# A change to a kernel

A Trainium2 kernel in raw Bass. Each change is traced through the code before it is run; then its result is given, and at the end why.

## The inputs

From the reference program:

~~~python
kernel_name = 'mk_adj_preln_d4_adj_r2_9f3f6d'
~~~

The reference program's inputs, by name, type and shape:

~~~text
x: float32 [8, 1024, 64]
adj: float32 [1024, 1024]
L0_gnn_H: float32 [1024, 64]
L0_gnn_W: float32 [64, 64]
L0_gnn_W_ind: float32 [64, 64]
L0_gnn_a_node: float32 [64]
L0_gnn_a_gn: float32 [64]
L0_gnn_a_ge: float32 [64]
L0_gnn_fcW: float32 [64, 128]
L0_gnn_fcb: float32 [128]
L0_gnn_av: float32 [128]
L1_gnn_W: float32 [64, 64]
L1_gnn_a: float32 [128]
L2_gnn_net_params: float32 [8192]
L3_gnn_Wh: float32 [8, 64, 128]
L3_gnn_bh: float32 [8, 128]
L3_gnn_W_out: float32 [1024, 64]
L3_gnn_b_out: float32 [64]
~~~

## The kernel

This version passes the check below. Parts that the changes do not touch are left out, as marked.

~~~python
from contextlib import ExitStack, contextmanager
import concourse.bass as bass
from concourse import mybir
ALU = mybir.AluOpType
ACT = mybir.ActivationFunctionType
F32 = mybir.dt.float32
F32R = mybir.dt.float32r
BF16 = mybir.dt.bfloat16
AX = mybir.AxisListType.X
P = 128
B, N, F = 8, 1024, 64
NT = N // P
HALF = N // 2
QUARTER = N // 4
HEADS, HID = 8, 128
NEG = -2.0 ** 53
# ... lines 17 to 20 left out
    def __init__(self, eng, sem, base=0):
        self.eng, self.sem, self.base, self.n = eng, sem, base, 0
# ... lines 23 to 28 left out
    before = nc.snapshot_sems()
# ... lines 30 to 34 left out
def layer_norm(nc, m, name, g):
    with ExitStack() as ctx:
# ... lines 37 to 39 left out
        sq = ctx.enter_context(nc.sbuf_tensor(name + "_sq", [P, rows, F], F32))
# ... lines 41 to 49 left out
        cleared = nc.alloc_semaphore(name + "_cleared")
# ... lines 51 to 95 left out
def last_attention(nc, m, w, d, x_saved):
# ... lines 97 to 102 left out
    RING = 4
    with ExitStack() as ctx:
        def sb(n, shape, dt=F32):
            return ctx.enter_context(nc.sbuf_tensor(f"{name}_{n}", shape, dt))
        def sem(n):
            return nc.alloc_semaphore(f"{name}_{n}")
        wh_t, wz, wo, bias, weights_t = w.wh_t, w.wz, w.wo, w.bias, w.weights_t
# ... lines 110 to 116 left out
        row_sum = sb("row_sum", [P, 2, NT])
# ... lines 118 to 144 left out
        weights_loaded = sem("weights_loaded")
# ... lines 146 to 424 left out
        def _(dve):
            def split_rows(n, part):
                dve.wait_ge(x_hi_ready, 2 * n + part + 1)
                cols = slice(part * HALF, (part + 1) * HALF)
# ... lines 429 to 443 left out
            def mask_tile(i):
# ... lines 445 to 448 left out
                if g < HEAD_UNITS:
                    mask, scale = m.mask[:, t, :], m.row_scale[:, t, g // HEADS:g // HEADS + 1]
                else:
                    b = g - HEAD_UNITS
                    dve.wait_ge(mask_built, b * NT + t + 1)
                    mask, scale = masks[:, t % 4, :], row_flag[:, b, t:t + 1]
# ... lines 455 to 508 left out
        def _(act):
            def round_rows(n, part):
                act.wait_ge(x_turned, 2 * n + part + 1)
                act.copy(xs[:, n % 2, part * HALF:(part + 1) * HALF],
                         m.ps_low[:, prep_bank(n, part), :]).then_inc(x_hi_ready, 1)
# ... lines 514 to 545 left out
            def final_activate(g):
# ... lines 547 to 553 left out
                for t in range(NT):
                    cols = slice(t * F, (t + 1) * F)
                    act.activation(hidden[:, cols], m.ps_low[:, 0, cols], ACT.Relu,
                                   scale=inv_high[:, g % 2, t:t + 1])
                    ins = act.activation(share[:, cols], m.ps_low[:, 0, cols], ACT.Identity,
                                         scale=inv_low[:, g % 2, t:t + 1])
# ... lines 560 to 576 left out
            def take_rows(b):
                act.wait_ge(rows_turned, b + 1)
                act.copy(m.h[:, :, b, :].rearrange("p (h c) f -> p h c f", h=2),
                         m.ps_low[:, 1, :].rearrange("p (c h f) -> p h c f", h=2, f=F)).then_inc(rows_back, 1)
# ... lines 581 to 679 left out
def project(nc, m, ctx, name, weight, width, dests):
    turned = ctx.enter_context(nc.sbuf_tensor(name + "_turned", [P, B // 2, N], F32))
# ... lines 682 to 729 left out
        self.nc, self.ctx, self.name, self.clear, self.loads = nc, ctx, name, [], []
# ... lines 731 to 737 left out
        for row, col, src in parts:
# ... lines 739 to 749 left out
    g.member_rows = g.buffer("member_rows", [P, NT, F])
    g.member_cols = g.buffer("member_cols", [P, N])
# ... lines 752 to 774 left out
    g.weights_t = g.buffer("weights_t", [P, 2, N // 32, NT, 32])
# ... lines 776 to 786 left out
def graph_layer(nc, m, g):
    QB = B // 2
    with ExitStack() as ctx:
        def sb(n, shape, dt=F32):
            return ctx.enter_context(nc.sbuf_tensor(f"gl_{n}", shape, dt))
        def sem(n):
            return nc.alloc_semaphore(f"gl_{n}")
        mean, var = sb("mean", [P, QB, NT, 2]), sb("var", [P, QB, NT, 2])
        sq = sb("sq", [P, 2, NT, 2, F])
        turned = sb("turned", [P, 2, N])
# ... lines 797 to 804 left out
        counts = sb("counts", [B, N])
        cleared, weights_loaded = sem("cleared"), sem("weights_loaded")
# ... lines 807 to 810 left out
        projected, rounded, parted = (
            [sem(f"projected{r}") for r in range(2)], [sem(f"rounded{r}") for r in range(2)],
            [sem(f"parted{r}") for r in range(2)])
        mixed, mix_bent = sem("mixed"), sem("mix_bent")
# ... lines 815 to 818 left out
        counted, counts_taken, counts_turned, marked = (
            sem("counted"), sem("counts_taken"), sem("counts_turned"), sem("marked"))
        block = ctx.enter_context(nc.Block())
        def pair(q):
            return slice(2 * q, 2 * q + 2)
        def half(k):
            return slice(k * HALF, (k + 1) * HALF)
        def tiles(k):
            return slice(4 * k, 4 * k + 4)
        def project_bank(r):
            return m.ps_score[:, 1 - r, :].rearrange("p (t c) -> p t c", c=P)
        def mix_bank(q, k):
            return m.ps_low[:, q % 2 * 2 + k, :]
# ... lines 832 to 843 left out
        def _(pe):
# ... lines 845 to 899 left out
            def count(j):
                pe.wait_ge(lives_ready, j + 1)
                for k in range(2):
                    ins = pe.matmul(m.ps_score[0:B, 0, half(k)], lives[:, j, :], m.adj_t[:, j, half(k)],
                                    start=(j == 0), stop=(j == NT - 1))
                if j == NT - 1:
                    ins.then_inc(counted, 1)
# ... lines 907 to 937 left out
        def _(act):
            def square(q):
                act.wait_ge(centred, q + 1)
                act.activation(sq[:, q % 2, :, :, :], m.h[:, :, pair(q), :], ACT.Square).then_inc(squared, 1)
            def root(q):
                act.wait_ge(var_ready, q + 1)
                act.activation(var[:, q, :, :], var[:, q, :, :], ACT.Sqrt).then_inc(std_ready, 1)
            def copy_turned(q):
                act.wait_ge(x_turned, q + 1)
                if q >= 2:
                    act.wait_ge(projected[0], 2 * (q - 1))
                act.copy(turned[:, q % 2, :], m.ps_score[:, 0, :]).then_inc(x_copied, 1)
# ... lines 950 to 997 left out
        def _(dve):
            link = Chain(dve, step)
            def centre(q):
                x, h, mu = m.x[:, :, pair(q), :], m.h[:, :, pair(q), :], mean[:, q, :, :]
                link(dve.tensor_reduce(mu, x, AX, ALU.add))
                link(dve.tensor_scalar(mu, mu, 1.0 / F, None, ALU.mult))
                dve.tensor_tensor(h, x, mu.unsqueeze(3).to_broadcast([P, NT, 2, F]), ALU.subtract)\
                   .then_inc(centred, 1)
            def spread(q):
# ... lines 1007 to 1010 left out
            def finish(q):
                s, h = var[:, q, :, :], m.h[:, :, pair(q), :]
                dve.wait_ge(std_ready, q + 1)
                link(dve.reciprocal(s, s))
                dve.wait_ge(centred, q + 1)
                dve.scalar_tensor_tensor(out=h, in0=h, scalar=0.0,
                                         in1=s.unsqueeze(3).to_broadcast([P, NT, 2, F]),
                                         op0=ALU.max, op1=ALU.mult).then_inc(normed, 1)
# ... lines 1019 to 1109 left out
def graph_attention_layer(nc, m, g):
    name = "gat"
    TILES = B * NT
    Q = 32
    NB = N // Q
    RING = 4
    STRETCH = (0, 6, 12, 18, 25, NB)
    with ExitStack() as ctx:
        def sb(n, shape, dt=F32):
            return ctx.enter_context(nc.sbuf_tensor(f"{name}_{n}", shape, dt))
        def sem(n):
            return nc.alloc_semaphore(f"{name}_{n}")
# ... lines 1122 to 1155 left out
        weights_t = sb("weights_t", [P, 2, NB, NT, Q])
# ... lines 1157 to 1161 left out
        row_sum = sb("row_sum", [P, 2, NT])
# ... lines 1163 to 1234 left out
        def _(pe):
            def add_row(i):
# ... lines 1237 to 1240 left out
                for half in range(2):
                    cols = slice(half * HALF, (half + 1) * HALF)
# ... lines 1243 to 1245 left out
            def open_banks(i):
                if i >= 2:
                    pe.wait_ge(masked_ready, i - 1)
                for half in range(2):
                    cols = slice(half * HALF, (half + 1) * HALF)
# ... lines 1251 to 1299 left out
        def _(dve):
            def mask_tile(i):
                u, t = i // NT, i % NT
                if by_pool(i):
                    dve.wait_ge(bent, i + 1)
                    dve.wait_ge(mask_raised, i + 1 - rowed(i))
                    mask = raised[:, t // 2, :]
                else:
                    dve.wait_ge(scores_ready, rowed(i))
                    mask = m.mask[:, t, :]
# ... lines 1310 to 1351 left out
        def _(act):
# ... lines 1353 to 1381 left out
            act.copy(e2_turned[:], m.ps_low[0:B * NT, 0, 0:P]).then_inc(e2_taken, 1)
# ... lines 1383 to 1385 left out
            act.copy(e2_parts[:], e2_flat[:]).then_inc(e2_hi, 1)
# ... lines 1387 to 1399 left out
        def _(pool):
# ... lines 1401 to 1417 left out
            for u in range(B + 2):
                if 1 <= u < B:
                    for t in range(1, NT, 2):
                        raise_mask(u * NT + t)
                if u >= 2:
# ... lines 1423 to 1462 stand in the diff
            return slice(k * HALF, (k + 1) * HALF)
        def tiles(k):
            return slice(4 * k, 4 * k + 4)
        def project_bank(k, lo, hi):
            return m.ps_low[:, 2 * k:2 * k + 2, :].rearrange("p a (c n) -> p (a c) n", n=2 * P)[:, :, lo:hi]
        def value_part(part, q, k):
# ... lines 1469 to 1489 stand in the diff
                pool.memset(c[:], 0.0).then_inc(cleared, 1)
            pool.memset(m.ident[:], 0.0).then_inc(pool_step, 1)
            pool.wait_ge(pool_step, 1)
            pool.affine_select(out=m.ident[:], in_=m.ident[:], compare_op=ALU.not_equal, fill=1.0,
                               base=0, pattern=[[-1, P]], channel_multiplier=1).then_inc(built, 1)
            pool.memset(an_w[:], 0.0).then_inc(built, 1)
            pool.memset(hyp.upper[:], 1.0).then_inc(pool_step, 1)
# ... lines 1497 to 1500 left out
            pool.wait_ge(weights_loaded, 16 * len(g.loads))
            pool.tensor_scalar(edge_mask[:], g.member_cols[:], 0.0, NEG, ALU.is_le, ALU.mult).then_inc(built, 1)
            pool.tensor_scalar(g.member_rows[:], g.member_rows[:], 0.0, NEG, ALU.is_le, ALU.mult)
            pool.wait_ge(built, 3)
            pool.tensor_scalar(g.member_cols[:], g.member_cols[:], 0.0, None, ALU.is_gt)
            for k in range(2):
# ... lines 1507 to 1559 stand in the diff
                for t in range(NT):
                    ins = pe.transpose(m.ps_score[:, 0, t * P:(t + 1) * P],
                                       scores[:, q % 2, t * P:(t + 1) * P], m.ident[:])
# ... lines 1563 to 1574 stand in the diff
            pe.matmul(m.ps_low[:, 0, 0:F], rows, vecs[:, 0:1].to_broadcast([F, F]), start=True, stop=True)
            pe.matmul(m.ps_low[:, 0, F:F + 1], rows, vecs[:, 1:2], start=True, stop=True)
            pe.matmul(m.ps_low[:, 0, P:P + F], vecs[:, 2:3].to_broadcast([F, P]), m.ident[0:F, 0:F],
                      start=True, stop=True).then_inc(folded, 1)
            pe.wait_ge(placed, 1)
            for q in range(QB):
# ... lines 1581 to 1600 stand in the diff
        def _(act):
            def square(q):
# ... lines 1603 to 1609 stand in the diff
                act.activation(var[:, q, :, :], var[:, q, :, :], ACT.Sqrt).then_inc(std_ready, 1)
# ... lines 1611 to 1628 stand in the diff
                    act.wait_ge(w_turned, q - 1)
                act.copy(scores[:, q % 2, :], m.ps_score[:, 1, :]).then_inc(taken, 1)
            def exp_scores(q):
                act.wait_ge(masked, q + 1)
                act.activation(scores[:, q % 2, :], scores[:, q % 2, :], ACT.Exp, scale=-1.0,
                               bias=neg_max[:, q:q + 1], accum_out=row_sum[:, q:q + 1]).then_inc(exp_ready, 1)
            def copy_weights(q):
                act.wait_ge(w_turned, q + 1)
                if q >= 2:
                    act.wait_ge(summed, q - 1)
# ... lines 1639 to 1664 stand in the diff
            def centre(q):
                x, h, mu = m.x[:, :, pair(q), :], m.h[:, :, pair(q), :], mean[:, q, :, :]
                dve.wait_ge(x_loaded[q], 16)
                link(dve.tensor_reduce(mu, x, AX, ALU.add))
                link(dve.tensor_scalar(mu, mu, 1.0 / F, None, ALU.mult))
                dve.tensor_tensor(h, x, mu.unsqueeze(3).to_broadcast([P, NT, 2, F]), ALU.subtract)\
                   .then_inc(centred, 1)
# ... lines 1672 to 1678 stand in the diff
                dve.wait_ge(std_ready, q + 1)
                link(dve.reciprocal(s, s))
                dve.wait_ge(centred, q + 1)
# ... lines 1682 to 1692 stand in the diff
                link(dve.scalar_tensor_tensor(out=s, in0=s, scalar=0.2, in1=s, op0=ALU.mult, op1=ALU.max))
                if q == 0:
                    dve.wait_ge(built, 3)
                dve.tensor_tensor_reduce(s, s, edge_mask[:], -1.0, HUGE, ALU.add, ALU.min,
                                         neg_max[:, q:q + 1]).then_inc(masked, 1)
            def take_gate(q):
                dve.wait_ge(gated, q + 1)
                dve.tensor_copy(hyp.gate[:, :, pair(q)],
                                m.ps_score[:, 0, 0:2 * NT].rearrange("p (t b) -> p t b", b=2)).then_inc(gate_taken, 1)
            def scale(q):
# ... lines 1703 to 1715 stand in the diff
            dve.wait_ge(built, 2)
            for k in range(2):
                rows = slice(k * F, (k + 1) * F)
# ... lines 1719 to 1743 stand in the diff
    fc_w = g.fc_w[:].rearrange("p (k f) -> p k f", k=2)
    with ExitStack() as part:
        def psb(n, shape, dt=F32):
            return part.enter_context(nc.sbuf_tensor(f"table_{n}", shape, dt))
        def sem(n):
            return nc.alloc_semaphore(f"table_{n}")
        elus = psb("elus", [P, B, F])
        elus_t = psb("elus_t", [F, B, P])
        hidden = psb("hidden", [P, B, P])
        pick_hi = psb("pick_hi", [P, B * F + 18], F32R)
        pick_all = psb("pick_all", [P, B * F + 18])
# ... lines 1755 to 1769 stand in the diff
        rank, members = hyp.rank, g.member_cols
        def mix_bank(t):
# ... lines 1772 to 1800 stand in the diff
                if t >= 2:
                    pe.wait_ge(divided, t - 1)
                for j in range(NT):
                    for part in (hyp.v_hi, hyp.v_lo):
                        ins = pe.matmul(mix_bank(t), m.adj_t[:, j, t * P:(t + 1) * P], part[:, j, :],
                                        start=(j == 0 and part is hyp.v_hi),
                                        stop=(j == NT - 1 and part is hyp.v_lo))
                ins.then_inc(mixed, 1)
            mix(0)
            pe.wait_ge(elued, 1)
# ... lines 1811 to 1821 stand in the diff
                pe.matmul(m.ps_low[:, 2 + half, :], fc_w[0:F, 0, :],
                          elus_t[:, 4 * half:4 * half + 4, :].rearrange("p b e -> p (b e)"),
                          start=True, stop=True).then_inc(hidden_ready, 1)
            mix(2)
            pe.wait_ge(tanh_ready, 2)
            for b in range(B):
# ... lines 1828 to 1852 stand in the diff
            dve.tensor_scalar(neg_all[:], flat, -1.0, None, ALU.mult).then_inc(collected, 1)
            dve.tensor_scalar(pick_all[:, 0:B * F], flat, 1.0, None, ALU.add)
            dve.memset(pick_all[:, B * F + 16:], 1.0)
            link(dve.tensor_tensor(options[:], hyp.edge_rows[:],
                                   hyp.edge_vec[:].unsqueeze(1).to_broadcast([P, B, F]), ALU.mult))
            dve.tensor_reduce(pick_all[:, B * F + B:B * F + 2 * B], options[:], AX, ALU.add)
# ... lines 1859 to 1895 stand in the diff
    with ExitStack() as ctx:
        def sb(n, shape, dt=F32):
            return ctx.enter_context(nc.sbuf_tensor(f"{name}_{n}", shape, dt))
        hyp = Mem()
        hyp.upper = sb("upper", [F, 2, EN])
        hyp.edge_vec = sb("edge_vec", [P, F])
        hyp.edge_rows = sb("edge_rows", [P, B, F])
        hyp.slots = sb("slots", [P, 1])
        hyp.linked = linked = sb("linked", [P, NT])
        hyp.rank = rank = sb("rank", [P, N])
        hyp.slots_int = slots_int = sb("slots_int", [P, 1], mybir.dt.int32)
        hyp.picks = picks = sb("picks", [P, B * F + 18], F32R)
        hyp.picks_neg = picks_neg = sb("picks_neg", [P, B * F], F32R)
        hyp.ident_r = ident_r = sb("ident_r", [P, P], F32R)
        hyp.best = best = sb("best", [P, NT, B])
        hyp.gate = gate = sb("gate", [P, NT, B])
        hyp.neighbours = neighbours = sb("neighbours", [P, NT, B, F])
# ... lines 1913 to 1917 left out
        hyp.v_hi, hyp.v_lo = split(nc, late, name + "_v", [P, NT, B * F])
        hypergraph_edges(nc, m, g, d, hyp)
        hyp.h1_hi, hyp.h1_lo = h1_hi, h1_lo = split(nc, late, name + "_h1", [P, NT, B * F])
        hypergraph_table(nc, m, g, hyp)
        with ExitStack() as part:
            def psb(n, shape, dt=F32):
                return part.enter_context(nc.sbuf_tensor(f"{name}_{n}", shape, dt))
            def sem(n):
                return nc.alloc_semaphore(f"{name}_{n}")
            pick = psb("pick", [P, N], F32R)
            beta = psb("beta", [P, NT, B])
            coef = psb("coef", [P, NT, B])
            diff = m.marks[:].rearrange("p (a n) -> p a n", a=2)
            blend_exp = psb("blend_exp", [P, 2, B * F])
            share = psb("share", [P, 4, B * F])
# ... lines 1933 to 1939 stand in the diff
                sem("beta_asked"), sem("coef_asked"), sem("beta_exped"), sem("coef_exped"))
            diff_ready, blend_ready, blend_exped, share_ready, share_added = (
# ... lines 1942 to 1956 left out
            def _(pe):
                with pe.Fori(0, slot_count(pe)) as k:
# ... lines 1959 to 1963 left out
                    def row_pair(t):
                        pe.wait_ge(rows_taken, k * NT + max(t + 1, 3))
                        row, away = row_banks(t)
                        cols = slice(t * P, (t + 1) * P)
# ... lines 1968 to 1983 left out
            def _(act):
                with act.Fori(0, slot_count(act)) as k:
                    act.wait_ge(beta_asked, k + 1)
                    act.activation(beta[:], beta[:], ACT.Exp, scale=-1.0).then_inc(beta_exped, 1)
# ... lines 1988 to 1991 left out
                        act.activation(blend_exp[:, t % 2, :], row_banks(t)[0], ACT.Exp,
                                       bias=minus_one[:, 0:1]).then_inc(blend_exped, 1)
# ... lines 1994 to 2001 stand in the diff
                    pool.nop().then_inc(coef_seen, 1)
                    pool.tensor_copy(pool_coef[:], coef[:]).then_inc(coef_taken, 1)
                    pool.wait_ge(coef_taken, k + 2)
                    for t in range(NT):
                        pool.wait_ge(share_ready, k * NT + t + 1)
                        s = share[:, t % 4, :]
                        pool.tensor_tensor(by_batch(s), by_batch(s), along(pool_coef, t), ALU.mult)\
                            .then_inc(scaled, 1)
                        pool.wait_ge(scaled, k * NT + t + 1)
# ... lines 2011 to 2013 left out
            def _(dve):
# ... lines 2015 to 2017 left out
                dve.nop().then_inc(rows_taken, 3)
                dve.nop().then_inc(coef_taken, 1)
                steps = 6
                dve.tensor_scalar(pick[:], rank[:], 0.0, None, ALU.is_equal).then_inc(picked, 1)
                dve.wait_ge(picked, 1)
                with dve.Fori(0, slot_count(dve)) as k:
# ... lines 2024 to 2028 left out
                    dve.scalar_tensor_tensor(out=coef[:], in0=coef[:], scalar=0.0,
                                             in1=linked[:].unsqueeze(2).to_broadcast([P, NT, B]),
                                             op0=ALU.min, op1=ALU.mult).then_inc(coef_asked, 1)
# ... lines 2032 to 2034 left out
                    def scale_away(t):
# ... lines 2036 to 2038 left out
                        dve.tensor_tensor(by_batch(diff[:, t % 2, :]), by_batch(row_banks(t)[1]),
                                          along(beta, t), ALU.mult).then_inc(diff_ready, 1)
                    def add_share(t):
# ... lines 2042 to 2048 left out
                        dve.nop().then_inc(rows_taken, 1)
# ... lines 2050 to 2068 left out
def mix_pair(nc, m, name, neighbours, coef_sum, fc_w, fc_b, av):
    with ExitStack() as ctx:
        def sb(n, shape, dt=F32):
            return ctx.enter_context(nc.sbuf_tensor(f"{name}_{n}", shape, dt))
        def sem(n):
            return nc.alloc_semaphore(f"{name}_{n}")
        turned = sb("pair_t", [P, 2, 2, N])
# ... lines 2076 to 2080 left out
        hid, tanhed, parted, scored, exped = (
# ... lines 2082 to 2085 left out
        def _(pe):
# ... lines 2087 to 2107 left out
            for b in range(B):
                q = b // 2
                for s in range(2):
# ... lines 2111 to 2114 left out
                    for half in range(2):
                        cols = slice(half * HALF, (half + 1) * HALF)
# ... lines 2117 to 2137 left out
        def _(dve):
# ... lines 2139 to 2144 left out
            def copy_turned(q, i):
                s, half = i // 2, i % 2
                dve.wait_ge(turned_out, 4 * q + i + 1)
                if q >= 2:
                    dve.wait_ge(hid, 4 * q - 4)
                dve.tensor_copy(turned[:, q % 2, s, half * HALF:(half + 1) * HALF],
                                m.ps_turn[:, half, :]).then_inc(turned_in, 1)
# ... lines 2152 to 2175 left out
def four_layers(nc, d):
    with ExitStack() as ctx:
        m = Mem()
        def sb(n, shape, dt=F32):
            return ctx.enter_context(nc.sbuf_tensor(n, shape, dt))
        m.x = sb("x_sb", [P, NT, B, F])
        m.h = sb("h_sb", [P, NT, B, F])
        m.mask = sb("adj_mask", [P, NT, N], BF16)
        m.deg_inv = sb("deg_inv", [P, NT])
        m.ident = sb("ident", [P, P])
        m.row_scale = sb("row_scale", [P, NT, B])
        m.marks = sb("marks", [P, N])
        m.ps_score = ctx.enter_context(nc.psum_tensor("ps_score", [P, 2, N], F32))
        m.ps_low = ctx.enter_context(nc.psum_tensor("ps_low", [P, 4, HALF], F32))
# ... lines 2190 to 2239 left out
~~~

## The check

Each version is built for the chip and then run in the instruction-level simulator with its race detector on. The run must end, and the outputs must be finite and agree with the reference within bounds. A version can fail by a data race, a semaphore race, a deadlock, NaN or inf, wrong values, a read of memory that it has not written, or a refusal by the build. The simulator fills memory that was never written with NaN and refuses most reads of bytes that still belong to an earlier tile. The race detector takes semaphore waits and drains, with what follows from them, as order. Queue order serves between TensorE's matmuls and transposes, except in the row-tile case below; on another engine it does not order a compute instruction's write after an earlier compute instruction's read, whatever the distance. It also counts as data races, when nothing orders them, two engines on one PSUM bank and 32-partition quadrant, reads included; two matmuls from different row tiles of one tiling mode into one bank and quadrant; and two Pool instructions in which different Q7 cores both read or both write the same 16 partitions, the cores being counted from each operand's start partition. A wait on an engine's compute instruction covers its earlier compute instructions. Most reads of SBUF or PSUM bytes last written under another tensor's name are refused, padding included.

## Change 1, to the kernel above

~~~diff
--- before.py
+++ after.py
@@ -1423,40 +1423,46 @@
                     add_rows(u - 2)
 def hypergraph_edges(nc, m, g, d, hyp):
     QB = B // 2
-    RING = 4
     w, w_t, vecs = g.w, g.w_t, g.vecs
     with ExitStack() as ctx:
         def sb(n, shape, dt=F32):
             return ctx.enter_context(nc.sbuf_tensor(f"edge_{n}", shape, dt))
         def sem(n):
             return nc.alloc_semaphore(f"edge_{n}")
-        adj_ring = hyp.neighbours[:].rearrange("p (r t) b f -> p r (t b f)", r=RING)
+        adj_low = hyp.neighbours[:].rearrange("p (r t) b f -> p r (t b f)", r=NT // 2)
+        adj_high = sb("adj_high", [P, NT // 2, N])
         edge_mask = sb("mask", [P, N])
         an_w = sb("an_w", [P, P])
         sel = sb("sel", [P, 2, P])
         mean, var = sb("mean", [P, QB, NT, 2]), sb("var", [P, QB, NT, 2])
-        sq = [m.marks, sb("sq", [P, N])]
         turned = sb("turned", [P, 2, N])
         scores = sb("scores", [P, 2, N])
         weights_t = sb("weights_t", [P, 2, NT, P])
+        sq = [m.marks[:], weights_t[:, 1, :, :].rearrange("p t e -> p (t e)")]
+        ones = sb("ones", [F, P])
+        counts = sb("counts", [P, NT])
+        total = m.marks
         neg_max, row_sum = sb("neg_max", [P, QB]), sb("row_sum", [P, QB])
         pair_rows = sb("pair_rows", [P, QB, P])
         x_loaded = [sem(f"x_loaded{q}") for q in range(QB)]
         cleared, weights_loaded = sem("cleared"), sem("weights_loaded")
-        adj_loaded = [sem(f"adj_loaded{r}") for r in range(RING)]
+        adj_loaded = [sem(f"adj_loaded{t}") for t in range(NT)]
         pool_step, built = sem("pool_step"), sem("built")
-        adj_masked, adj_turned, adj_copied, adj_summed = (
-            sem("adj_masked"), sem("adj_turned"), sem("adj_copied"), sem("adj_summed"))
+        adj_turned, adj_copied = sem("adj_turned"), sem("adj_copied")
+        counted, filled = sem("counted"), sem("filled")
         step, folded, placed = sem("step"), sem("folded"), sem("placed")
         centred, squared, var_ready, std_ready = (
             sem("centred"), sem("squared"), sem("var_ready"), sem("std_ready"))
         normed, x_turned, x_copied = sem("normed"), sem("x_turned"), sem("x_copied")
         projected, rounded, parted = sem("projected"), sem("rounded"), sem("parted")
+        rows_taken = sem("rows_taken")
         gated, gate_taken = sem("gated"), sem("gate_taken")
         spread, taken, masked, exp_ready = sem("spread"), sem("taken"), sem("masked"), sem("exp_ready")
         w_turned, w_copied, summed, scaled = sem("w_turned"), sem("w_copied"), sem("summed"), sem("scaled")
         doubled = sem("doubled")
         block = ctx.enter_context(nc.Block())
+        def adj(t):
+            return adj_low[:, t, :] if t < NT // 2 else adj_high[:, t - NT // 2, :]
         def pair(q):
             return slice(2 * q, 2 * q + 2)
         def half(k):
@@ -1469,21 +1475,17 @@
             return part[:, tiles(k), q * P:(q + 1) * P]
         @block.sync
         def _(sp):
-            def load_adj(t):
-                if t >= RING:
-                    sp.wait_ge(adj_turned, t - RING + 1)
-                    sp.wait_ge(adj_masked, t - RING + 1)
-                    sp.wait_ge(adj_summed, t - RING + 1)
-                sp.dma_start(adj_ring[:, t % RING, :], d["adj"][t * P:(t + 1) * P, :])\
-                  .then_inc(adj_loaded[t % RING], 16)
-            for q in range(QB):
-                sp.dma_start(m.x[:, :, pair(q), :], d["x"][:, :, pair(q), :]).then_inc(x_loaded[q], 16)
-                if q == 0:
-                    sp.wait_ge(cleared, len(g.clear))
-                    for place, src in g.loads:
-                        sp.dma_start(place, src).then_inc(weights_loaded, 16)
-            for t in range(NT):
-                load_adj(t)
+            sp.dma_start(m.x[:, :, pair(0), :], d["x"][:, :, pair(0), :]).then_inc(x_loaded[0], 16)
+            sp.dma_start(m.x[:, :, pair(1), :], d["x"][:, :, pair(1), :]).then_inc(x_loaded[1], 16)
+            sp.wait_ge(cleared, len(g.clear))
+            for place, src in g.loads:
+                sp.dma_start(place, src).then_inc(weights_loaded, 16)
+            sp.dma_start(adj(0), d["adj"][0:P, :]).then_inc(adj_loaded[0], 16)
+            sp.dma_start(m.x[:, :, pair(2), :], d["x"][:, :, pair(2), :]).then_inc(x_loaded[2], 16)
+            sp.dma_start(adj(1), d["adj"][P:2 * P, :]).then_inc(adj_loaded[1], 16)
+            sp.dma_start(m.x[:, :, pair(3), :], d["x"][:, :, pair(3), :]).then_inc(x_loaded[3], 16)
+            for t in range(2, NT):
+                sp.dma_start(adj(t), d["adj"][t * P:(t + 1) * P, :]).then_inc(adj_loaded[t], 16)
         @block.gpsimd
         def _(pool):
             for c in g.clear:
@@ -1507,53 +1509,52 @@
                 for c in range(2):
                     ins = pool.tensor_copy(sel[:, k, c * F:(c + 1) * F], m.ident[:, k * F:(k + 1) * F])
             ins.then_inc(built, 1)
-            for t in range(NT):
-                pool.wait_ge(adj_loaded[t % RING], 16 * (t // RING + 1))
-                pool.tensor_scalar(m.mask[:, t, :], adj_ring[:, t % RING, :], 0.0, NEG, ALU.is_le, ALU.mult)\
-                    .then_inc(adj_masked, 1)
         @block.tensor
         def _(pe):
             def turn(q):
                 pe.wait_ge(normed, q + 1)
+                if q:
+                    pe.wait_ge(gate_taken, q)
                 if q >= 2:
-                    pe.wait_ge(scaled, q - 1)
-                elif q:
-                    pe.wait_ge(gate_taken, q)
+                    pe.wait_ge(w_copied, q - 1)
                 for t in range(NT):
                     ins = pe.transpose(m.ps_score[:, 0, t * P:(t + 1) * P],
                                        m.h[:, t, pair(q), :].rearrange("p a f -> p (a f)"), m.ident[:])
                 ins.then_inc(x_turned, 1)
             def turn_adj(t):
-                pe.wait_ge(adj_loaded[t % RING], 16 * (t // RING + 1))
+                pe.wait_ge(adj_loaded[t], 16)
                 if t:
                     pe.wait_ge(adj_copied, t)
                 if t % 2:
                     pe.wait_ge(taken, t // 2 + 1)
                 for j in range(NT):
                     ins = pe.transpose(m.ps_score[:, 1, j * P:(j + 1) * P],
-                                       adj_ring[:, t % RING, j * P:(j + 1) * P], m.ident[:])
+                                       adj(t)[:, j * P:(j + 1) * P], m.ident[:])
                 ins.then_inc(adj_turned, 1)
             def project(q):
                 pe.wait_ge(x_copied, q + 1)
                 if q:
                     pe.wait_ge(parted, 2 * q)
+                    pe.wait_ge(rows_taken, 2 * q)
+                if q >= 2:
+                    pe.wait_ge(scaled, q - 1)
                 for t in range(NT):
                     c = t % 2 * 2 * P
                     ins = pe.matmul(m.ps_low[:, t // 2, c:c + 2 * P], turned[:, q % 2, t * P:(t + 1) * P],
                                     w[:, 0:2 * P], start=True, stop=True)
                     if t % 4 == 3:
                         ins.then_inc(projected, 1)
+            def find_gate(q):
+                for t in range(NT):
+                    ins = pe.matmul(m.ps_score[:, 0, 2 * t:2 * t + 2], turned[:, q % 2, t * P:(t + 1) * P],
+                                    w[:, 2 * P:2 * P + 2], start=True, stop=True)
+                ins.then_inc(gated, 1)
             def spread_scores(q):
                 pe.wait_ge(adj_copied, 2 * q + 1)
                 for k in range(2):
                     ins = pe.matmul(m.ps_score[:, 1, half(k)], an_w[:], turned[:, q % 2, half(k)],
                                     start=True, stop=True)
                 ins.then_inc(spread, 1)
-            def find_gate(q):
-                for t in range(NT):
-                    ins = pe.matmul(m.ps_score[:, 0, 2 * t:2 * t + 2], turned[:, q % 2, t * P:(t + 1) * P],
-                                    w[:, 2 * P:2 * P + 2], start=True, stop=True)
-                ins.then_inc(gated, 1)
             def turn_weights(q):
                 pe.wait_ge(exp_ready, q + 1)
                 pe.wait_ge(gate_taken, min(q + 2, QB))
@@ -1563,12 +1564,23 @@
                 ins.then_inc(w_turned, 1)
             def sum_rows(q):
                 pe.wait_ge(w_copied, q + 1)
-                pe.wait_ge(rounded, 2 * q + 2)
+                pe.wait_ge(parted, 2 * min(q + 2, QB))
+                pe.wait_ge(rows_taken, 2 * min(q + 2, QB))
+                if q + 1 == QB:
+                    pe.wait_ge(scaled, q)
                 for t in range(NT):
-                    ins = pe.matmul(m.ps_score[:, 0, 0:P], weights_t[:, q % 2, t, :],
+                    ins = pe.matmul(m.ps_low[:, 3, 0:P], weights_t[:, q % 2, t, :],
                                     m.h[:, t, pair(q), :].rearrange("p a f -> p (a f)"),
                                     start=(t == 0), stop=(t == NT - 1))
                 ins.then_inc(summed, 1)
+            def count():
+                pe.wait_ge(filled, 1)
+                pe.wait_ge(built, 4)
+                pe.wait_ge(adj_copied, NT)
+                for k in range(2):
+                    ins = pe.matmul(m.ps_score[:, 1, half(k)], ones[:], g.member_cols[0:F, half(k)],
+                                    start=True, stop=True)
+                ins.then_inc(counted, 1)
             pe.wait_ge(weights_loaded, 16 * len(g.loads))
             pe.wait_ge(built, 1)
             rows = w_t[:].rearrange("o a f -> o (a f)")
@@ -1581,20 +1593,20 @@
                 turn(q)
                 turn_adj(2 * q)
                 project(q)
+                find_gate(q)
                 spread_scores(q)
-                find_gate(q)
+                if q:
+                    turn_weights(q - 1)
                 turn_adj(2 * q + 1)
                 if q:
-                    turn_weights(q - 1)
                     sum_rows(q - 1)
-            pe.wait_ge(scaled, QB - 1)
+            pe.wait_ge(w_copied, QB - 1)
             turn_weights(QB - 1)
+            count()
             sum_rows(QB - 1)
             pe.wait_ge(scaled, QB)
-            pe.wait_ge(adj_copied, NT)
-            pe.wait_ge(built, 4)
             for k in range(2):
-                ins = pe.matmul(m.ps_score[:, 1, k * HALF:k * HALF + QB * F], sel[:, k, :],
+                ins = pe.matmul(m.ps_low[:, 2, k * QB * F:(k + 1) * QB * F], sel[:, k, :],
                                 pair_rows[:, :, k * F:(k + 1) * F], start=True, stop=True)
             ins.then_inc(doubled, 1)
         @block.scalar
@@ -1603,7 +1615,7 @@
                 act.wait_ge(centred, q + 1)
                 if q >= 2:
                     act.wait_ge(var_ready, q - 1)
-                act.activation(sq[q % 2][:].rearrange("p (t b f) -> p t b f", b=2, f=F), m.h[:, :, pair(q), :],
+                act.activation(sq[q % 2].rearrange("p (t b f) -> p t b f", b=2, f=F), m.h[:, :, pair(q), :],
                                ACT.Square).then_inc(squared, 1)
             def root(q):
                 act.wait_ge(var_ready, q + 1)
@@ -1611,18 +1623,17 @@
             def copy_turned(q):
                 act.wait_ge(x_turned, q + 1)
                 if q >= 2:
-                    act.wait_ge(gated, q - 1)
+                    act.wait_ge(spread, q - 1)
                 act.copy(turned[:, q % 2, :], m.ps_score[:, 0, :]).then_inc(x_copied, 1)
             def copy_adj(t):
                 act.wait_ge(adj_turned, t + 1)
                 act.copy(m.adj_t[:, :, t * P:(t + 1) * P],
                          m.ps_score[:, 1, :].rearrange("p (j i) -> p j i", j=NT)).then_inc(adj_copied, 1)
-            def take_rows(q):
-                for k in range(2):
-                    act.wait_ge(projected, 2 * q + k + 1)
-                    act.copy(m.h[:, tiles(k), pair(q), :].rearrange("p t b f -> p t (b f)"),
-                             project_bank(k, 0, P))
-                    act.copy(value_part(hyp.v_hi, q, k), project_bank(k, P, 2 * P)).then_inc(rounded, 1)
+            def take_rows(q, k):
+                act.wait_ge(projected, 2 * q + k + 1)
+                act.copy(value_part(hyp.v_hi, q, k), project_bank(k, P, 2 * P)).then_inc(rounded, 1)
+                act.copy(m.h[:, tiles(k), pair(q), :].rearrange("p t b f -> p t (b f)"),
+                         project_bank(k, 0, P)).then_inc(rows_taken, 1)
             def copy_scores(q):
                 act.wait_ge(spread, q + 1)
                 if q >= 2:
@@ -1639,26 +1650,33 @@
                 act.copy(weights_t[:, q % 2, :, :].rearrange("p t e -> p (t e)"), m.ps_score[:, 0, :])\
                    .then_inc(w_copied, 1)
             square(0)
+            square(1)
             root(0)
-            square(1)
-            for q in range(QB):
+            copy_turned(0)
+            root(1)
+            copy_adj(0)
+            take_rows(0, 0)
+            square(2)
+            take_rows(0, 1)
+            root(2)
+            copy_scores(0)
+            square(3)
+            copy_adj(1)
+            root(3)
+            exp_scores(0)
+            for q in range(1, QB):
                 copy_turned(q)
                 copy_adj(2 * q)
-                take_rows(q)
-                if q == 0:
-                    root(1)
+                take_rows(q, 0)
+                take_rows(q, 1)
                 copy_scores(q)
+                copy_weights(q - 1)
                 copy_adj(2 * q + 1)
                 exp_scores(q)
-                if q:
-                    copy_weights(q - 1)
-                if q + 2 < QB:
-                    square(q + 2)
-                    root(q + 2)
             copy_weights(QB - 1)
             act.wait_ge(doubled, 1)
             act.copy(hyp.edge_rows[:].rearrange("p (q k) f -> p k q f", k=2)[:, 0, :, :],
-                     m.ps_score[:, 1, 0:QB * F].rearrange("p (q f) -> p q f", f=F))
+                     m.ps_low[:, 2, 0:QB * F].rearrange("p (q f) -> p q f", f=F))
         @block.vector
         def _(dve):
             link = Chain(dve, step)
@@ -1672,7 +1690,7 @@
             def spread_out(q):
                 s = var[:, q, :, :]
                 dve.wait_ge(squared, q + 1)
-                link(dve.tensor_reduce(s, sq[q % 2][:].rearrange("p (t b f) -> p t b f", b=2, f=F), AX, ALU.add))
+                link(dve.tensor_reduce(s, sq[q % 2].rearrange("p (t b f) -> p t b f", b=2, f=F), AX, ALU.add))
                 dve.tensor_scalar(s, s, 1.0 / F, EPS, ALU.mult, ALU.add).then_inc(var_ready, 1)
             def finish(q):
                 s, h = var[:, q, :, :], m.h[:, :, pair(q), :]
@@ -1682,11 +1700,11 @@
                 dve.scalar_tensor_tensor(out=h, in0=h, scalar=0.0,
                                          in1=s.unsqueeze(3).to_broadcast([P, NT, 2, F]),
                                          op0=ALU.max, op1=ALU.mult).then_inc(normed, 1)
-            def part_values(q):
-                for k in range(2):
-                    dve.wait_ge(rounded, 2 * q + k + 1)
-                    dve.tensor_tensor(value_part(hyp.v_lo, q, k), project_bank(k, P, 2 * P),
-                                      value_part(hyp.v_hi, q, k), ALU.subtract).then_inc(parted, 1)
+            def part_values(q, k):
+                dve.wait_ge(rounded, 2 * q + k + 1)
+                dve.wait_ge(rows_taken, 2 * q + k + 1)
+                dve.tensor_tensor(value_part(hyp.v_lo, q, k), project_bank(k, P, 2 * P),
+                                  value_part(hyp.v_hi, q, k), ALU.subtract).then_inc(parted, 1)
             def mask(q):
                 dve.wait_ge(taken, q + 1)
                 s = scores[:, q % 2, :]
@@ -1703,13 +1721,23 @@
                 dve.wait_ge(exp_ready, q + 1)
                 link(dve.reciprocal(row_sum[:, q:q + 1], row_sum[:, q:q + 1]))
                 dve.wait_ge(summed, q + 1)
-                dve.tensor_scalar(pair_rows[:, q, :], m.ps_score[:, 0, 0:P], row_sum[:, q:q + 1], None,
+                dve.tensor_scalar(pair_rows[:, q, :], m.ps_low[:, 3, 0:P], row_sum[:, q:q + 1], None,
                                   ALU.mult).then_inc(scaled, 1)
-            def sum_adj(t):
-                dve.wait_ge(adj_loaded[t % RING], 16 * (t // RING + 1))
-                dve.tensor_reduce(m.deg_inv[:, t:t + 1], adj_ring[:, t % RING, :], AX, ALU.add)\
-                   .then_inc(adj_summed, 1)
+            def read_adj(t):
+                dve.wait_ge(adj_loaded[t], 16)
+                dve.tensor_scalar(m.mask[:, t, :], adj(t), 0.0, NEG, ALU.is_le, ALU.mult)
+                link(dve.tensor_reduce(m.deg_inv[:, t:t + 1], adj(t), AX, ALU.add))
+            def rank_members():
+                dve.wait_ge(counted, 1)
+                link(dve.tensor_scalar(total[:], m.ps_score[:, 1, :], 0.0, None, ALU.is_equal))
+                link(dve.tensor_tensor(hyp.rank[:], g.member_cols[:], total[:], ALU.max))
+                link(dve.scalar_tensor_tensor(out=total[:], in0=total[:], scalar=float(F),
+                                              in1=m.ps_score[:, 1, :], op0=ALU.mult, op1=ALU.add))
+                link(dve.tensor_reduce(hyp.slots[:], total[:], AX, ALU.max))
+                dve.tensor_copy(hyp.slots_int[:], hyp.slots[:])
+            dve.memset(ones[:], 1.0).then_inc(filled, 1)
             centre(0)
+            centre(1)
             spread_out(0)
             finish(0)
             dve.wait_ge(folded, 1)
@@ -1719,25 +1747,37 @@
                 dve.tensor_copy(an_w[rows, rows], m.ps_low[rows, 0, 0:F])
                 dve.tensor_copy(w[rows, 2 * P + k:2 * P + k + 1], m.ps_low[rows, 0, F:F + 1])
             dve.tensor_copy(hyp.edge_vec[:], m.ps_low[:, 0, P:P + F]).then_inc(placed, 1)
-            centre(1)
             spread_out(1)
+            centre(2)
             finish(1)
-            for q in range(QB):
-                part_values(q)
+            part_values(0, 0)
+            spread_out(2)
+            part_values(0, 1)
+            centre(3)
+            take_gate(0)
+            mask(0)
+            finish(2)
+            spread_out(3)
+            finish(3)
+            read_adj(0)
+            read_adj(1)
+            for q in range(1, QB):
+                read_adj(2 * q)
+                part_values(q, 0)
+                part_values(q, 1)
+                take_gate(q)
                 mask(q)
-                take_gate(q)
-                if q:
-                    scale(q - 1)
-                sum_adj(2 * q)
-                if q + 2 < QB:
-                    centre(q + 2)
-                    spread_out(q + 2)
-                    finish(q + 2)
-                sum_adj(2 * q + 1)
+                read_adj(2 * q + 1)
+                scale(q - 1)
+            link(dve.tensor_scalar(m.deg_inv[:], m.deg_inv[:], 1.0, None, ALU.max))
+            link(dve.reciprocal(m.deg_inv[:], m.deg_inv[:]))
+            link(dve.tensor_reduce(counts[:], g.member_rows[:], AX, ALU.max))
+            dve.tensor_scalar(hyp.linked[:], counts[:], 0.0, None, ALU.is_equal)
+            rank_members()
             scale(QB - 1)
             dve.wait_ge(doubled, 1)
             dve.tensor_copy(hyp.edge_rows[:].rearrange("p (q k) f -> p k q f", k=2)[:, 1, :, :],
-                            m.ps_score[:, 1, HALF:HALF + QB * F].rearrange("p (q f) -> p q f", f=F))
+                            m.ps_low[:, 2, QB * F:2 * QB * F].rearrange("p (q f) -> p q f", f=F))
 def hypergraph_table(nc, m, g, hyp):
     EN = F
     fc_b, av = g.fc_b, g.av
@@ -1755,15 +1795,12 @@
         neg_all = psb("neg_all", [P, B * F])
         neg_hi = psb("neg_hi", [P, B * F], F32R)
         options = psb("options", [P, B, EN])
-        counts = psb("counts", [P, NT])
-        total = m.marks
-        ones = psb("ones", [EN, P])
         step, exped, elued, turned, copied = (
             sem("step"), sem("exped"), sem("elued"), sem("turned"), sem("copied"))
         hidden_ready, tanh_ready, scored, collected, rounded = (
             sem("hidden_ready"), sem("tanh_ready"), sem("scored"), sem("collected"), sem("rounded"))
         h1_rounded = sem("h1_rounded")
-        counted, filled, ranked = sem("counted"), sem("filled"), sem("ranked")
+        ranked, rows_split = sem("ranked"), sem("rows_split")
         mixed, divided = sem("mixed"), sem("divided")
         block = part.enter_context(nc.Block())
         flat = hyp.edge_rows[:].rearrange("p b f -> p (b f)")
@@ -1772,29 +1809,45 @@
             return m.ps_low[:, t % 2, :]
         @block.scalar
         def _(act):
+            def round_rows(t):
+                act.copy(hyp.h1_hi[:, t, :], m.h[:, t, :, :].rearrange("p b f -> p (b f)")).then_inc(h1_rounded, 1)
+            def divide(t):
+                act.wait_ge(mixed, t + 1)
+                act.activation(hyp.neighbours[:, t, :, :].rearrange("p b f -> p (b f)"), mix_bank(t),
+                               ACT.Copy, scale=m.deg_inv[:, t:t + 1]).then_inc(divided, 1)
             act.activation(elus[:], hyp.edge_rows[:], ACT.Exp).then_inc(exped, 1)
             act.copy(hyp.ident_r[:], m.ident[:])
+            round_rows(0)
+            round_rows(1)
+            divide(0)
             act.wait_ge(turned, 1)
             act.copy(elus_t[:, 4:8, :].rearrange("p b e -> p (b e)"), m.ps_score[0:F, 0, HALF:N]).then_inc(copied, 1)
+            act.wait_ge(collected, 1)
+            act.copy(neg_hi[:], neg_all[:]).then_inc(rounded, 1)
+            act.copy(hyp.picks_neg[0:F, :], neg_all[0:F, :])
+            round_rows(2)
+            divide(1)
             for half in range(2):
                 act.wait_ge(hidden_ready, half + 1)
                 act.activation(hidden[:, 4 * half:4 * half + 4, :],
                                m.ps_low[:, 2 + half, :].rearrange("p (b e) -> p b e", b=4),
                                ACT.Tanh, bias=fc_b[:, 0:1]).then_inc(tanh_ready, 1)
-            act.wait_ge(collected, 1)
-            act.copy(neg_hi[:], neg_all[:]).then_inc(rounded, 1)
-            act.copy(hyp.picks_neg[0:F, :], neg_all[0:F, :])
+            for t in range(3, NT):
+                round_rows(t)
+            divide(2)
             act.wait_ge(collected, 2)
             act.copy(pick_hi[:], pick_all[:]).then_inc(rounded, 1)
             act.copy(hyp.picks[0:F, :], pick_all[0:F, :])
-            for t in range(NT):
-                act.copy(hyp.h1_hi[:, t, :], m.h[:, t, :, :].rearrange("p b f -> p (b f)")).then_inc(h1_rounded, 1)
+            for t in range(3, NT):
+                divide(t)
         @block.gpsimd
         def _(pool):
             for t in range(NT):
                 pool.wait_ge(h1_rounded, t + 1)
                 pool.tensor_tensor(hyp.h1_lo[:, t, :], m.h[:, t, :, :].rearrange("p b f -> p (b f)"),
-                                   hyp.h1_hi[:, t, :], ALU.subtract)
+                                   hyp.h1_hi[:, t, :], ALU.subtract).then_inc(rows_split, 1)
+            pool.wait_ge(rows_split, NT)
+            pool.memset(m.h[:], 0.0)
         @block.tensor
         def _(pe):
             def mix(t):
@@ -1811,11 +1864,11 @@
             for b in range(B):
                 ins = pe.transpose(m.ps_score[0:F, 0, b * P:(b + 1) * P], elus[:, b, :], m.ident[:])
             ins.then_inc(turned, 1)
-            pe.wait_ge(filled, 1)
             for half in range(2):
                 cols = slice(half * HALF, (half + 1) * HALF)
-                ins = pe.matmul(m.ps_score[:, 1, cols], ones[:], members[0:EN, cols], start=True, stop=True)
-            ins.then_inc(counted, 1)
+                ins = pe.matmul(m.ps_score[:, 1, cols], hyp.upper[:].rearrange("p a e -> p (a e)"),
+                                rank[0:EN, cols], start=True, stop=True)
+            ins.then_inc(ranked, 1)
             mix(1)
             pe.wait_ge(copied, 2)
             for half in range(2):
@@ -1828,25 +1881,11 @@
                 pe.matmul(m.ps_score[:, 0, b:b + 1], hidden[:, b, :], av[:], start=True, stop=True)
             pe.matmul(m.ps_score[:, 0, HALF:N].rearrange("p (b e) -> p b e", b=B), av[:].to_broadcast([P, P]),
                       hidden[:, :, 0:EN], start=True, stop=True).then_inc(scored, 1)
-            pe.wait_ge(filled, 3)
-            for half in range(2):
-                cols = slice(half * HALF, (half + 1) * HALF)
-                ins = pe.matmul(m.ps_score[:, 1, cols], hyp.upper[:].rearrange("p a e -> p (a e)"),
-                                rank[0:EN, cols], start=True, stop=True)
-            ins.then_inc(ranked, 1)
             for t in range(3, NT):
                 mix(t)
         @block.vector
         def _(dve):
             link = Chain(dve, step)
-            def divide(t):
-                dve.wait_ge(mixed, t + 1)
-                dve.tensor_scalar(hyp.neighbours[:, t, :, :].rearrange("p b f -> p (b f)"), mix_bank(t),
-                                  m.deg_inv[:, t:t + 1], None, ALU.mult).then_inc(divided, 1)
-            link(dve.memset(ones[:], 1.0))
-            dve.nop().then_inc(filled, 1)
-            link(dve.tensor_scalar(m.deg_inv[:], m.deg_inv[:], 1.0, None, ALU.max))
-            link(dve.reciprocal(m.deg_inv[:], m.deg_inv[:]))
             dve.wait_ge(exped, 1)
             link(dve.tensor_scalar(elus[:], elus[:], 1.0, -1.0, ALU.min, ALU.add))
             dve.tensor_tensor(elus[:], elus[:], hyp.edge_rows[:], ALU.max).then_inc(elued, 1)
@@ -1859,37 +1898,22 @@
             dve.wait_ge(turned, 1)
             dve.tensor_copy(elus_t[:, 0:4, :].rearrange("p b e -> p (b e)"), m.ps_score[0:F, 0, 0:HALF])\
                .then_inc(copied, 1)
-            divide(0)
-            dve.wait_ge(counted, 1)
-            link(dve.tensor_scalar(total[:], m.ps_score[:, 1, :], 0.0, None, ALU.is_equal))
-            link(dve.tensor_tensor(rank[:], members[:], total[:], ALU.max))
-            dve.nop().then_inc(filled, 1)
-            link(dve.scalar_tensor_tensor(out=total[:], in0=total[:], scalar=float(EN),
-                                          in1=m.ps_score[:, 1, :], op0=ALU.mult, op1=ALU.add))
-            dve.nop().then_inc(filled, 1)
-            divide(1)
-            link(dve.tensor_reduce(hyp.slots[:], total[:], AX, ALU.max))
-            link(dve.tensor_copy(hyp.slots_int[:], hyp.slots[:]))
-            link(dve.tensor_reduce(counts[:], g.member_rows[:], AX, ALU.max))
-            dve.tensor_scalar(hyp.linked[:], counts[:], 0.0, None, ALU.is_equal)
-            dve.wait_ge(rounded, 1)
-            dve.tensor_tensor(hyp.picks_neg[F:P, :], neg_all[F:P, :], neg_hi[F:P, :], ALU.subtract)
-            divide(2)
-            dve.wait_ge(scored, 1)
-            dve.tensor_copy(pick_all[:, B * F:B * F + B], m.ps_score[:, 0, 0:B]).then_inc(collected, 1)
             dve.wait_ge(ranked, 1)
             link(dve.scalar_tensor_tensor(out=rank[:], in0=m.ps_score[:, 1, :], scalar=1.0,
                                           in1=rank[:], op0=ALU.add, op1=ALU.mult))
-            link(dve.tensor_scalar(rank[:], rank[:], -1.0, None, ALU.add))
-            dve.wait_ge(rounded, 2)
-            dve.tensor_tensor(hyp.picks[F:P, :], pick_all[F:P, :], pick_hi[F:P, :], ALU.subtract)
+            dve.tensor_scalar(rank[:], rank[:], -1.0, None, ALU.add)
+            dve.wait_ge(rounded, 1)
+            dve.tensor_tensor(hyp.picks_neg[F:P, :], neg_all[F:P, :], neg_hi[F:P, :], ALU.subtract)
+            dve.wait_ge(scored, 1)
+            dve.tensor_copy(pick_all[:, B * F:B * F + B], m.ps_score[:, 0, 0:B]).then_inc(collected, 1)
             edge_scores = m.ps_score[:, 0, HALF:N].rearrange("p (b e) -> p b e", b=B)
             for t in range(NT):
                 link(dve.tensor_tensor(options[:], edge_scores,
                                        g.member_rows[:, t, :].unsqueeze(1).to_broadcast([P, B, EN]), ALU.add))
                 link(dve.tensor_reduce(hyp.best[:, t, :], options[:], AX, ALU.max))
-                if t >= 3:
-                    divide(t)
+                if t == 3:
+                    dve.wait_ge(rounded, 2)
+                    dve.tensor_tensor(hyp.picks[F:P, :], pick_all[F:P, :], pick_hi[F:P, :], ALU.subtract)
 def hypergraph_layer(nc, m, g, d):
     name = "hyp"
     EN = F
@@ -1933,7 +1957,6 @@
             pool_coef = psb("pool_coef", [P, NT, B])
             step, picked, small_ready, rows_ready, rows_taken = (
                 sem("stepd"), sem("picked"), sem("small_ready"), sem("rows_ready"), sem("rows_taken"))
-            sums_zeroed = sem("sums_zeroed")
             coef_ready, coef_seen, coef_taken, scaled = (
                 sem("coef_ready"), sem("coef_seen"), sem("coef_taken"), sem("scaled_d"))
             beta_asked, coef_asked, beta_exped, coef_exped = (
@@ -1994,8 +2017,6 @@
             @block.gpsimd
             def _(pool):
                 rows = m.h[:].rearrange("p t b f -> p t (b f)")
-                pool.memset(m.h[:], 0.0).then_inc(sums_zeroed, 1)
-                pool.wait_ge(sums_zeroed, 1)
                 pool.nop().then_inc(share_added, 4)
                 with pool.Fori(0, slot_count(pool)) as k:
                     pool.wait_ge(coef_ready, k + 1)
~~~

### Trace

1. Hunks in order.
- Names: `adj_low` views `hyp.neighbours` as 4 slots; new `adj_high`; `sq[1]` now lies in `weights_t[:, 1]`; `ones`, `counts`, `total = m.marks` move here; new `rows_taken`, `counted`, `filled`; `adj_loaded` has 8 semaphores.
- SP: eight adjacency loads without a ring, interleaved with x loads.
- Pool: the `m.mask` loop goes.
- PE: `turn`, `project`, `find_gate`, `sum_rows` (now `ps_low` bank 3), new `count()`, and the doubling matmuls (now `ps_low` bank 2).
- ACT: new order; `take_rows(q, k)`; the final copy reads `ps_low` bank 2.
- DVE: new order; `read_adj`, `rank_members`, deg_inv, `counts` and `linked`; the final copy reads `ps_low` bank 2.
- Table: `divide` goes to ACT, counting leaves, Pool clears `m.h`. Slot loop: the `sums_zeroed` lines go.

2. Adjacency loads. Can a load overwrite a tile still in use? `adj(t)` gives 0..3 in `adj_low` and 4..7 in `adj_high`, each loaded once with its own semaphore going 0 to 16. `turn_adj(t)` and `read_adj(t)` both wait `adj_loaded[t], 16`. With no slot reuse, the removed waits have nothing left to protect.

3. The alias `sq[1]` over `weights_t[:, 1]`. Does `copy_weights(1)` overwrite squares still being read? It waits `w_turned` 2, which comes after `exp_ready` 2, which comes after `masked` 2. DVE issues `mask(1)` after `spread_out(3)`, and a wait on it covers the earlier reduce. `square(3)` waits `var_ready` 2, so `spread_out(1)` has finished. The alias holds; both names use one tensor.

4. Start-up cycle check. ACT runs `square(0)`, `square(1)`, `root(0)`, `copy_turned(0)`, `root(1)`. DVE has centred 0 and 1 before `spread_out(0)`, so `centred` reaches 2. `finish(0)` gives `normed` 1 and the fold gives `placed`; PE turns x, ACT copies it, and `root(1)` follows `spread_out(1)`. `square(2)` needs `centred` 3, and `centre(2)` precedes `finish(1)`. `root(2)` needs `spread_out(2)`, whose `squared` 3 is issued earlier on ACT. `square(3)` needs `centred` 4, before `take_gate(0)`. `root(3)` needs `spread_out(3)`, which sits after `mask(0)` (`taken` 1, from the earlier `copy_scores(0)`) and `finish(2)`. No cycle appears.

5. Middle trip q=2. `turn(2)` waits `gate_taken` 2 and `w_copied` 1, so both readers of `ps_score[:, 0]` are done. `copy_turned(2)` waits `spread` 1; `spread_scores(0)` is the last PE reader of `turned[:, 0]`. `project(2)` waits `parted` 4, `rows_taken` 4, `scaled` 1. `turn_weights(1)` waits `gate_taken` 3. `sum_rows(1)` waits `parted` 6 and `rows_taken` 6 before writing bank 3. `part_values` waits for `rows_taken` too, so ACT and DVE never share a projection bank. Last trip: `sum_rows(3)` waits `scaled` 3. These orders are complete.

6. `count()`. Who writes `ones` and `member_cols`? `filled` 1 covers the DVE memset. `built` 4 sits on the last `sel` copy, which Pool issues after `member_cols`. `adj_copied` 8 frees `ps_score[:, 1]`. `total` in `m.marks` is overwritten after the linked `spread_out(2)` reduce. Operands are fp32, `[64,128]` by `[64,512]`, one bank each.

7. `link(dve.tensor_reduce(counts[:], g.member_rows[:], AX, ALU.max))`. Who last wrote those bytes, and is that ordered? Pool issues `edge_mask ... .then_inc(built, 1)`, then `pool.tensor_scalar(g.member_rows[:], g.member_rows[:], 0.0, NEG, ...)` with no increment, then `pool.wait_ge(built, 3)`, `member_cols`, and `sel` with `built` 4. The count is ident 1, an_w 2, edge_mask 3, sel 4, in agreement with the existing waits, so the left-out lines add none. DVE has waited only `built` 2 and, in `mask(0)`, `built` 3, which stops one instruction short. Only `count()` waits `built` 4 before the end, and DVE learns of that through `counted`, inside `rank_members()`, two calls after this reduce. Earlier `summed` values come from PE instructions issued before `count()`. So this is a Pool write and a DVE read of `member_rows` with no order between them. In the old code the read stood in the table block, a block later.

8. Ending of the edge block. PE writes both doubling products into `ps_low[:, 2, k * QB * F:(k + 1) * QB * F]`: columns 0..255 and 256..511, fp32, exactly one 2 KiB bank. Two `start=True` groups on disjoint columns, neither accumulating further, leave correct data. Then ACT does `act.wait_ge(doubled, 1)` and copies `m.ps_low[:, 2, 0:QB * F]`, while DVE does `dve.wait_ge(doubled, 1)` and copies `m.ps_low[:, 2, QB * F:2 * QB * F]`. Is either held behind the other? After `doubled`, neither waits on the other. The old code read `ps_score[:, 1, 0:256]` and `ps_score[:, 1, HALF:HALF + 256]`, two banks. The Trainium skill's PSUM page says that two engines on one bank and quadrant collide, ScalarE read against VectorE read included, disjoint columns too. Both cover all four quadrants. This is an unordered bank conflict on every schedule.

9. Table. Does ACT taking `divide` stall? `mix(2)` waits `divided` 1, issued before ACT's `turned` wait. `divide(1)` precedes `hidden_ready`, which depends on `copied` 2 and `mix(1)` only. `divide(2)` precedes `collected` 2, and `mix(3)` waits `divided` 2. Banks 0/1 for mixing and 2/3 for hidden stay apart. `ranked` now reads a `rank` finished a block earlier, and DVE rewrites it only after `ranked`.

10. Pool's `m.h` clear. Its wait `rows_split` 8 follows `h1_rounded` 8, so ACT's reads and Pool's own reads are done, and the slot loop starts in a later block. No fault there.

11. Space and operands. `adj_high` adds 16 KiB and the removed `sq` frees 4 KiB; the total cannot be formed from the printed lines. `ACT.Copy` takes a `[P, 1]` scale; the skill's ScalarE page allows a per-partition scale pointer.

12. Weighing. Two faults are expected, neither dependent on arithmetic: the unordered `member_rows` read, met first, and the ACT/DVE reads of `ps_low` bank 2 after `doubled`, certain on every schedule. Both are data races to the detector. A refusal for space is the lesser possibility. The forecast is a data race.

Verdict before the run: it fails with a data race (chance of passing: 3 in 100).

### Result

The version failed with a data race.

~~~text
RaceCondition: Single-core race (core 0)
READ(hyp_member_rows) without proper synchronization with prior op WRITE(hyp_member_rows) which is Pool instruction #14, but this READ is only synchronized with Pool instructions through #13.
Prior Instruction I-95 :  PL TensorScalarPtr out=[dt.float32@hyp_member_rows_set:[[512, 128], [1, 512]]] in=[dt.float32@hyp_member_rows_set:[[512, 128], [1, 512]], 0, -9007199254740992] op0=AluOpType.is_le reverse0=False op1=AluOpType.mult reverse1=False apply_transpose=False is_tensor_scalar_addr=False is_scalar_tensor_tensor=False is_tensor_tensor_scan=False negate_second_output=False 
Current Instruction I-686 : DVE TensorReduce wait:S[edge_step]>=33 out=[dt.float32@edge_counts_set:[[8, 128], [1, 8]]] in=[dt.float32@hyp_member_rows_set:[[512, 128], [64, 8], [1, 64]]] op=AluOpType.max axis=AxisListType.X  update:S[edge_step]++1
~~~

## Trying a fix

Step 7 found this race: Pool #14 is the increment-free `g.member_rows` write, just past the instruction #13 covered by `built` 3; DVE I-686 is the `counts` reduce. It needs `built` 4. Step 8's ACT and DVE reads of `ps_low` bank 2 are separated too, using banks 2 and 3.

~~~diff
--- before.py
+++ after.py
@@ -1607,5 +1607,5 @@
             pe.wait_ge(scaled, QB)
             for k in range(2):
-                ins = pe.matmul(m.ps_low[:, 2, k * QB * F:(k + 1) * QB * F], sel[:, k, :],
+                ins = pe.matmul(m.ps_low[:, 2 + k, 0:QB * F], sel[:, k, :],
                                 pair_rows[:, :, k * F:(k + 1) * F], start=True, stop=True)
             ins.then_inc(doubled, 1)
@@ -1772,4 +1772,5 @@
             link(dve.tensor_scalar(m.deg_inv[:], m.deg_inv[:], 1.0, None, ALU.max))
             link(dve.reciprocal(m.deg_inv[:], m.deg_inv[:]))
+            dve.wait_ge(built, 4)
             link(dve.tensor_reduce(counts[:], g.member_rows[:], AX, ALU.max))
             dve.tensor_scalar(hyp.linked[:], counts[:], 0.0, None, ALU.is_equal)
@@ -1778,5 +1779,5 @@
             dve.wait_ge(doubled, 1)
             dve.tensor_copy(hyp.edge_rows[:].rearrange("p (q k) f -> p k q f", k=2)[:, 1, :, :],
-                            m.ps_low[:, 2, QB * F:2 * QB * F].rearrange("p (q f) -> p q f", f=F))
+                            m.ps_low[:, 3, 0:QB * F].rearrange("p (q f) -> p q f", f=F))
 def hypergraph_table(nc, m, g, hyp):
     EN = F
~~~

The `sel` increment follows the `member_rows` write on Pool, and Pool never waits for DVE there, so the wait adds no cycle. Bank 3 is free because PE waits `scaled` 4, after its last DVE read, before doubling; ACT then reads only bank 2 and DVE only bank 3. No space or semaphore is added. A later hazard in the table or in lines left out remains the main risk, but a pass is expected. Chance of passing: 85 in 100.

The patched version passed the check.

The run confirms that the patched version has no race the detector reports; it was not run on a chip. The wait on `built` 4 cures the `member_rows` race. The write has no increment of its own, so the wait also covers the `member_cols` and `sel` instructions that Pool issues between the write and that increment. The second half of the doubling moves to bank 3, which gives up the packing into one bank; no run tested that hunk alone. Placing the `counts` reduce after `rank_members()`, behind `counted`, would also order the read.

## Why change 1 failed

The deciding rule comes from the check: a wait on an engine's compute instruction covers that instruction and its earlier compute instructions, and no later one. Before the change the read stood in the table block, after DVE's `wait_ge(doubled, 1)`, and PE had waited for `built` 4 before raising `doubled`.

The skill's overview says engines run in parallel and synchronize only through semaphores, so the order is missing on a chip too. A raw read would invert the test `counts == 0` behind `linked`. Pool would probably be long finished by then, so a visible error is unlikely (not run).

The trace in hindsight. Step 7 decided it and holds. It inferred from the existing waits that the left-out Pool lines add nothing to `built`; the message bears that out for `built` 3, and the lines from there to `built` 4 are printed.

Step 8's second fault stands in the failing version's code: both doubling products fill `ps_low` bank 2 (256 + 256 fp32 columns, 2048 bytes). The run stopped before it, so that collision was not run on its own. The patched version lacks it, with one product in bank 2 and the other in bank 3. Step 11's open space total is settled too: the build went through.

To carry over. When a read moves earlier, find the semaphore value that covers its producer, especially a producer with no increment of its own, and check that the reading engine has met that value before the read, by its own wait or through another engine that waited for it. When results are repacked, check whether two engines then access one PSUM bank and quadrant with no order between them.
